# A change to a kernel

A Trainium2 kernel in raw Bass. Each change is traced through the code before it is run; then its result is given, and at the end why.

## The inputs

From the reference program:

~~~python
kernel_name = 'mk_seq_postln_d1_jaxref_r4_567ec6'
~~~

The reference program's inputs, by name, type and shape:

~~~text
L0_attn_x: float32 [16, 512, 256]
L0_attn_in_proj_w: float32 [1024, 256]
L0_attn_conv_w: float32 [512, 1, 4]
L0_attn_conv_b: float32 [512]
L0_attn_x_proj_w: float32 [48, 512]
L0_attn_dt_proj_w: float32 [512, 16]
L0_attn_dt_proj_b: float32 [512]
L0_attn_A_log: float32 [512, 16]
L0_attn_D: float32 [512]
L0_attn_out_proj_w: float32 [256, 512]
L0_attn_conv_b_w: float32 [512, 1, 4]
L0_attn_conv_b_b: float32 [512]
L0_attn_x_proj_b_w: float32 [48, 512]
L0_attn_dt_proj_b_w: float32 [512, 16]
L0_attn_dt_proj_b_b: float32 [512]
L0_attn_A_b_log: float32 [512, 16]
L0_attn_D_b: float32 [512]
L0_ffn_norm_g: float32 [256]
L0_ffn_norm_b: float32 [256]
L0_ffn_slot_g: float32 [256]
L0_ffn_slot_b: float32 [256]
L0_ffn_scale: float32 [1]
L0_ffn_slot_embeds: float32 [16, 64, 256]
L0_ffn_Wg: float32 [16, 256, 512]
L0_ffn_bg: float32 [16, 512]
L0_ffn_Wu: float32 [16, 256, 512]
L0_ffn_bu: float32 [16, 512]
L0_ffn_Wd: float32 [16, 512, 256]
L0_ffn_bd: float32 [16, 256]
~~~

## The kernel

This version passes the check below. Parts that the changes do not touch are left out, as marked.

~~~python
from contextlib import ExitStack
import math
import concourse.bass as bass
from concourse import mybir
F32 = mybir.dt.float32
I32 = mybir.dt.int32
ALU = mybir.AluOpType
ACT = mybir.ActivationFunctionType
AX_X = mybir.AxisListType.X
P = 128
LN_EPS = 1e-5
SCAN_EPS = 1e-12
# ... lines 13 to 20 left out
NORM_STEPS = 2 + 3 + 3 * 3 + 1
# ... lines 22 to 50 left out
NORM_LINKS = NORM_STEPS - 1
def norm_steps(dve, link, src, dst, stats, mv, rstd, tmp, done):
    for k in range(NORM_STEPS):
        norm_step(dve, k, link, src, dst, stats, mv, rstd, tmp, done)
# ... lines 55 to 88 left out
def slot_tiles(table):
    anchors = [s for s, slot in enumerate(table) if slot in EARLIEST]
    tiles = []
    for s, slot in enumerate(table):
        first = max(a for a in anchors if a <= s)
        after = min([a for a in anchors if a > s], default=first)
        tile = EARLIEST[table[first]]
        if after > first:
            hold = [HOLD[kind] for kind, _ in table[first:after]]
# ... lines 98 to 105 stand in the diff
    B, L, DM = x.shape
    DI = in_wT.shape[1] // 2
    NDIR = dt_wT.shape[0]
    N = A_log.shape[-1]
    R = dt_wT.shape[1] - 1 - N
    KC = conv_w.shape[-1]
    KM, KI, LT = DM // P, DI // P, L // P
    S = slot_e.shape[0]
    E = sT_scr.shape[0]
    SE = S // E
    BIAS_ROW, C_ROW, XR = R + N, 64, x_wT.shape[-1]
    ST = S // P
    HS = 512
    PAD = KC - 1
    PAIRS = KI // 2
# ... lines 121 to 132 stand in the diff
    FR = 2
    VR = 6
    Y_LAG = 10
# ... lines 136 to 173 left out
    with ExitStack() as ctx:
        def sb(name, shape):
            return ctx.enter_context(nc.sbuf_tensor(name, shape, F32))
        def sem(name):
            return ctx.enter_context(nc.semaphore(name))
        y_ps = ctx.enter_context(nc.psum_tensor("y_ps", [P, 2, 512], F32))
        e_ps = ctx.enter_context(nc.psum_tensor("e_ps", [P, 2, 2, 512], F32))
        side = ctx.enter_context(nc.psum_tensor("side", [P, 2, 512], F32))
        w_in = sb("w_in", [P, KM, 2 * DI])
        b_conv_half = sb("b_conv_half", [P, NDIR, KI])
        w_x = sb("w_x", [P, NDIR, KI, XR])
        w_dt = sb("w_dt", [BIAS_ROW + 1, NDIR, DI])
        w_out = sb("w_out", [P, KI, DM])
# ... lines 187 to 189 left out
        guard_bias, one, cut = (consts[:, k:k + 1] for k in range(3))
        ident = sb("ident", [P, P])
        conv_diag = sb("conv_diag", [P, NDIR, KI, KC, P])
        d_diag = sb("d_diag", [P, NDIR, KI, P])
        seT = sb("seT", [P, KM, S])
        g_col, b_col = sb("g_col", [P, KM]), sb("b_col", [P, KM])
        xT_t = sb("xT_t", [P, KM, L])
# ... lines 197 to 204 left out
        x1 = sb("x1", [P, LT, DM])
        xn = sb("xn", [P, LT, DM])
        xnT = sb("xnT", [P, KM, L])
        stats, mv = sb("stats", [P, LT, 6]), sb("mv", [P, LT, 2])
        norm_t, idle = sb("norm_t", [P, 8, 2, LT]), consts[:, 3:4]
        rstd, tmp, var, shift = (norm_t[:, k] for k in range(4))
        slope, offset, three_halves = (norm_t[:, k] for k in range(4, 7))
        minus_mean, minus_one = norm_t[:, 7, 0], norm_t[:, 7, 1]
        sg_bc, sb_bc = xn[:, 0], xn[:, 1]
# ... lines 214 to 217 left out
        g_ring = sb("g_ring", [P, 3, 2, L])
        se = g_ring[:, 0:2].rearrange("p a b (c d) -> p (a b c) d", d=DM)
        f_ring = sb("f_ring", [P, FR, 2, L])
        z_ring = sb("z_ring", [P, 3, 2, L])
        v_ring = sb("v_ring", [P, VR, 2, L])
        v_own = sb("v_own", [P, 4, 2, L])
# ... lines 224 to 227 left out
        w_conv = row_t[:, 128:128 + NDIR * KI * KC].rearrange("p (d a b) -> p d a b", d=NDIR, a=KI)
        d_skip = row_t[:, 256:256 + NDIR * KI].rearrange("p (d a) -> p d a", d=NDIR)
        se_rstd, se_tmp = row_t[:, 8 * ST:9 * ST], row_t[:, 9 * ST:10 * ST]
        scale_bc = row_t[:, 10 * ST:10 * ST + 1]
        rowT_ring = sb("rowT_ring", [P, 2, L])
        disp_ring = sb("disp_ring", [P, 2, L])
        dispT_ring = sb("dispT_ring", [P, 2, L])
# ... lines 235 to 240 stand in the diff
        side_done = sem("side_done")
        side_free = [sem(f"side_free{q}") for q in range(2)]
        tanh_done = sem("tanh_done")
        half_done = sem("half_done")
        rsum_done, dtu_done, cut_done = sem("rsum_done"), sem("dtu_done"), sem("cut_done")
        e_done, f_done, g_done, scan_done, z_done = (
            sem(n) for n in ("e_done", "f_done", "g_done", "scan_done", "z_done"))
        v_pool, v_dve, v_used = sem("v_pool"), sem("v_dve"), sem("v_used")
        y_gated = sem("y_gated")
        chain, stats_done, mv_done, var_done, log_done, rough_done, rstd_chain, rstd_done, x1_done, xn_normed = (
            sem(n) for n in ("chain", "stats_done", "mv_done", "var_done", "log_done", "rough_done", "rstd_chain", "rstd_done", "x1_done", "xn_normed"))
        rmax_done, prob_done, rinv_done = sem("rmax_done"), sem("prob_done"), sem("rinv_done")
        cmax_done, cinv_done, disp_done = sem("cmax_done"), sem("cinv_done"), sem("disp_done")
        x1_stored, rinv_stored = sem("x1_stored"), sem("rinv_stored")
        b_loaded = [sem(f"b_loaded{k}") for k in range(3)]
# ... lines 256 to 262 stand in the diff
                if mode == "loop":
                    self.slot0 = b * SLOTS + len(PRO)
                    self.half0 = b * (SLOTS // 2)
# ... lines 266 to 274 left out
            def done(self, s):
# ... lines 276 to 295 left out
            def nth(self, s, kinds):
                loop = [r for r in range(SLOTS) if TABLE[r][0] in kinds]
                pro = [r for r in PRO if r in loop]
                if self.mode == "pro":
                    return pro.index(s) + 1
                return self.b * len(loop) + (len(pro) + loop.index(s) + 1)
# ... lines 302 to 320 stand in the diff
                row = bass.ds(at.seq(s), 1) if at.mode == "loop" else slice(0, 1)
                sp.wait_ge(side_free[at.bank(s)], at.freed(s))
                dst = bc_scr[1:][row, d].rearrange("o m l -> (o m) l")
                sp.dma_start(dst[0:N], xdbl[d][R:R + N]).then_inc(bc_stored[d], 16)
                sp.dma_start(dst[N:2 * N], xdbl[d][C_ROW:C_ROW + N]).then_inc(bc_stored[d], 16)
# ... lines 326 to 334 left out
            def stored(b, gi):
# ... lines 336 to 434 left out
            for q in range(2):
                sp.wait_ge(rowT_stored[q], ((B + 1) * 4 + 1) * 16)
                sp.wait_ge(sT_stored[q], ((B + 1) * 4 + 1) * KM * 16)
            for k in range(3):
                sp.wait_ge(b_loaded[k], (B * RING.count(k) + RING[:B_AHEAD].count(k)) * 16)
                sp.wait_ge(c_loaded[k], (B * RING.count(k) + RING[:C_AHEAD].count(k)) * 16)
        def both(row):
            return row.broadcast_to([P, 2, L])
# ... lines 443 to 448 stand in the diff
                d, i = int(TABLE[s][0][-1]), TABLE[s][1]
                for j in (s - 1, s):
                    pool.wait_ge(side_free[at.bank(j)], at.freed(j))
                pool.tensor_tensor(dtu[d][:], dt[d][:], u[d][:, i - 1:i + 1, PAD:], ALU.mult).then_inc(dtu_done, 1)
            def cut_chunks(at, s):
# ... lines 454 to 456 left out
                pool.tensor_tensor(dt[d][:, 1, 0:1] if d == 0 else dt[d][:, 0, L - 1:L], one, cut,
                                   ALU.mult).then_inc(cut_done, 1)
# ... lines 459 to 467 left out
            def times_c(b, i):
                k = RING[i % STEPS]
                pool.wait_ge(c_loaded[k], b * (RING.count(k) * 16) + (RING[:i].count(k) + 1) * 16)
                pool.wait_ge(z_done, b * STEPS + (i + 1 + CR))
                pool.wait_ge(v_used, b * TILES + (2 * (same_slot_before(i) + 1) + CR))
                pool.tensor_tensor(v_slot(i), z_ring[:, k], both(c_ring[:, k:k + 1]), ALU.mult).then_inc(v_pool, 1)
# ... lines 474 to 476 left out
            def rstds(now):
                pool.wait_ge(rough_done, now + 1)
                refine_rstds(pool, rstd_chain, now * RSTD_LINKS + 2, minus_mean, rstd, tmp, var, shift, three_halves, rstd_done)
            pro = At("pro", None, pool)
            for s in PRO:
                if TABLE[s] == ("dt0", 1):
                    dtu_of_pair(pro, s)
                    cut_chunks(pro, s)
            for gi in range(G_AHEAD):
                inputs(0, gi)
            for b in range(0, B, 1):
                at = At("loop", b, pool)
                for i in range(STEPS):
                    inputs(b, i + G_AHEAD)
# ... lines 491 to 502 left out
            variances(B)
            rstds(B)
        @block.scalar
# ... lines 506 to 516 stand in the diff
                d = int(kind[-1]) if kind[-1] in "01" else None
                if lag == (3 if kind in ("conv0", "conv1") else 2) and kind not in ("out", "cols"):
                    act.wait_ge(side_done, at.done(s))
                    if kind == "in0":
                        if i % 2 == 0 and at.mode == "loop":
                            act.wait_ge(dtu_done, at.now * (NDIR * PAIRS) + (part(1, i) + 1))
                        act.activation(xf_pad[:, i, PAD:], src, ACT.Copy).then_inc(free, 1)
                    elif kind == "res":
                        act.activation(res_gate[:, i], src, ACT.Tanh).then_inc(tanh_done, 1)
                    elif kind in ("conv0", "conv1"):
                        bias = b_conv_half[:, d, i:i + 1]
                        act.activation(u[d][:, i, PAD:], src, ACT.Identity, scale=0.5, bias=bias).then_inc(half_done, 1)
                        act.wait_ge(half_done, at.nth(s, ("conv0", "conv1")))
                        act.activation(src, src, ACT.Tanh, scale=0.5, bias=bias).then_inc(tanh_done, 1)
                    elif kind in ("x0", "x1"):
# ... lines 532 to 535 left out
                        act.activation(xdbl[d][C_ROW:C_ROW + N], c_rows if d == 0 else c_rows[:, ::-1], ACT.Copy,
                                       scale=0.5).then_inc(free, 1)
# ... lines 538 to 575 left out
            def normalize(now):
# ... lines 577 to 582 left out
                for t in range(LT):
                    ins = act.activation(x1[:, t], x1[:, t], ACT.Identity, scale=rstd[:, 0, t:t + 1],
                                         bias=shift[:, 0, t:t + 1])
                ins.then_inc(x1_done, 1)
            def decay(b, gi, h):
# ... lines 588 to 596 left out
                act.activation(e_ps[:, i % 2, h], dt[d][:, h], ACT.Exp, scale=a_neg[:, d, c, n:n + 1]).then_inc(e_done, 1)
            def guard(b, gi, h):
                i = gi % STEPS
                d, c, n = dir_of(2 * i), chunk_of(2 * i + h), state_of(2 * i)
                if i % N == 0 and h == 0:
                    act.wait_ge(rsum_done, b * (NDIR * PAIRS) + (gi // N + 1))
                if h == 0:
                    act.wait_ge(z_done, b * STEPS + (gi - FR + 1 + CR))
# ... lines 605 to 613 stand in the diff
            for b in range(0, B, 1):
                at = At("loop", b, act)
                for t in range(TILES):
# ... lines 617 to 619 left out
                        rough_rstds(b)
                    if t == APPLY_TILE:
                        normalize(b)
# ... lines 623 to 634 stand in the diff
            dve.memset(one, 1.0)
            dve.memset(cut, CUT)
            dve.memset(border[:, 0:L - 1], 1.0)
# ... lines 638 to 644 left out
            dve.memset(minus_one, -1.0)
            for pad in u:
                dve.memset(pad[:, :, 0:PAD], 0.0)
# ... lines 648 to 662 stand in the diff
                ins.then_inc(chain, 1)
                dve.wait_ge(chain, links[0])
            norm_steps(dve, link, se, se, se_stats, se_mv, se_rstd, se_tmp, se_normed)
            dve.wait_ge(se_normed, 1)
            for t in range(ST):
                ins = dve.tensor_tensor(se[:, t], se[:, t], sg_bc, ALU.mult)
            link(ins)
            for t in range(ST):
# ... lines 671 to 684 stand in the diff
            dve.tensor_scalar(a_neg[:], a_neg[:], A_LEAST, -1.0, ALU.max, ALU.mult).then_inc(const_done, 1)
            dve.wait_ge(const_done, 1)
            def side_step(at, s, lag):
                kind, i = TABLE[s]
                src, free = side[:, at.bank(s)], side_free[at.bank(s)]
                if kind == "out" and lag == 2:
                    if i == 0:
                        dve.wait_ge(x_loaded, at.seq(s) * 16 + 16)
                    dve.wait_ge(side_done, at.done(s))
                    both_t = x1[:, 2 * i:2 * i + 2]
                    dve.tensor_tensor(both_t, src.rearrange("p (a b) -> p a b", a=2), both_t, ALU.add).then_inc(free, 1)
# ... lines 696 to 733 left out
            def norm_stats(at):
# ... lines 735 to 737 left out
                for t in range(LT):
                    ins = dve.bn_stats(stats[:, t], x1[:, t])
                ins.then_inc(stats_done, 1)
            def norm_mean_var(at):
                dve.wait_ge(stats_done, at.now + 1)
                dve.memset(idle, 0.0)
                for t in range(LT):
                    ins = dve.bn_aggr(mv[:, t], stats[:, t])
                ins.then_inc(mv_done, 1)
            def y_gate(at, b, p):
                for i in (2 * p, 2 * p + 1):
                    s = TABLE.index(("res", i))
                    dve.wait_ge(side_free[at.bank(s)], at.freed(s, 1 if p == 0 else 1 - SLOTS // 2))
                dve.wait_ge(v_used, b * TILES + ((TILES // PAIRS if p == 0 else 0) + CR))
# ... lines 752 to 760 stand in the diff
                    e = e_ps[:, i % 2].rearrange("p a b -> p (a b)")
                    g = g_ring[:, RING[i]].rearrange("p a b -> p (a b)")
                    if dir_of(2 * i) == 1:
# ... lines 764 to 766 left out
                    dve.tensor_tensor_scan(e, e, g, 0.0, ALU.mult, ALU.add).then_inc(scan_done, 1)
# ... lines 768 to 783 left out
                for t in range(TILES):
# ... lines 785 to 795 left out
                    for s in range(SLOTS):
                        side_step(at, s, t - tile_of[s])
                    if t % 2 == 1 and on_dve(i):
# ... lines 799 to 823 stand in the diff
                bank = side[:, at.bank(s)]
                def read(kind, i):
                    other = TABLE.index((kind, i))
# ... lines 827 to 833 left out
                if kind in ("in0", "res"):
# ... lines 835 to 837 left out
                    for k in range(KM):
                        mm = pe.matmul(bank, w_in[:, k, m * P:(m + 1) * P], xT_t[:, k], start=(k == 0), stop=(k == KM - 1))
# ... lines 840 to 888 left out
                elif kind == "colsT":
                    pe.wait_ge(disp_done, at.seq(s) * ST + (i + 1))
                    for t in range(LT):
                        mm = pe.transpose(bank[:, t * P:(t + 1) * P], disp_ring[:, i % 2, t * P:(t + 1) * P], ident[:])
                elif kind == "slots":
                    read("colsT", i)
                    for k in range(KM):
                        for t in range(LT):
                            mm = pe.matmul(bank[:, k * P:(k + 1) * P], xn[:, t, k * P:(k + 1) * P],
                                           dispT_ring[:, i % 2, t * P:(t + 1) * P], start=(t == 0), stop=(t == LT - 1))
                mm.then_inc(side_done, 1)
            def add_state(b, t):
# ... lines 901 to 907 left out
                        pe.wait_ge(y_gated, b * PAIRS + (t // (TILES // PAIRS) + 1))
                v = v_slot(i)[:, t % 2]
                pe.matmul(y_ps[:, t % 2], ident[:], v, start=(t % (TILES // PAIRS) < 2),
# ... lines 911 to 917 stand in the diff
                    add_state(b, turn - Y_LAG)
                    for d, q, pair in SKIPS.get(turn, ()):
                        pe.matmul(y_ps[:, q], d_diag[:, d, 2 * pair + q], u[d][:, 2 * pair + q, PAD:],
# ... lines 921 to 924 left out
            for turn in range(Y_LAG):
                add_state(B, turn - Y_LAG)
# ... lines 927 to 933 stand in the diff
    SE = ROWS // (B + 1)
    ROWS = B * SE
    KF = F // P
    NT = min(512, ROWS)
# ... lines 938 to 951 stand in the diff
        bd_bc = [sb(f"x_bd{q}", [P, DO]) for q in range(2)]
        xT = [sb(f"x_xT{q}", [P, KM, ROWS]) for q in range(2)]
# ... lines 954 to 1133 stand in the diff
    N = a["A_log"].shape[-1]
    E, DM, F = a["Wg"].shape
    S = a["slots"].shape[0]
    x1 = nc.dram_tensor("x1_scr", (B + 1, L, DM), F32).ap()
    pT = nc.dram_tensor("pT_scr", (B + 1, P, S // P, L), F32).ap()
    rinv = nc.dram_tensor("rinv_scr", (B + 1, P, L // P), F32).ap()
    sT = nc.dram_tensor("sT_scr", (E, DM // P, P, (B + 1) * (S // E)), F32).ap()
    eo = nc.dram_tensor("eo_scr", (B, S, DM), F32).ap()
    bc = nc.dram_tensor("bc_scr", (B + 2, 2, 2 * N, L), F32).ap()
# ... lines 1143 to 1150 stand in the diff
    from concourse.bass_utils import run_bass_kernel_spmd
    at = {k.split("_", 2)[2]: np.asarray(v) for k, v in inputs.items() if k.startswith("L0_attn_")}
    ff = {k.split("_", 2)[2]: np.asarray(v) for k, v in inputs.items() if k.startswith("L0_ffn_")}
# ... lines 1154 to 1189 left out
~~~

## The check

Each version is built for the chip and then run in the instruction-level simulator with its race detector on. The run must end, and the outputs must be finite and agree with the reference within bounds. A version can fail by a data race, a semaphore race, a deadlock, NaN or inf, wrong values, a read of memory that it has not written, or a refusal by the build. The simulator fills memory that was never written with NaN and refuses most reads of bytes that still belong to an earlier tile.

## Change 1, to the kernel above

~~~diff
--- before.py
+++ after.py
@@ -98,8 +98,8 @@
             tile += int((EARLIEST[table[after]] - tile) * sum(hold[:s - first]) / sum(hold))
         tiles.append(max([tile] + tiles[-1:] + [t + 2 for t in tiles[-2:-1]]))
     return tiles
-AHEAD = tuple((kind, i) for kind in ("in0", "conv0", "conv1") for i in range(4)) + (
-    ("x0", 0), ("x1", 0), ("dt0", 0), ("dt0", 1))
+AHEAD = tuple((kind, i) for kind in ("in0", "conv0") for i in range(4)) + (
+    ("x0", 0), ("conv1", 0), ("dt0", 0), ("dt0", 1)) + tuple(("conv1", i) for i in range(1, 4)) + (("x1", 0),)
 EPILOGUE = ("out", "xnT", "rows", "cols", "rowsT", "colsT", "slots")
 def sequence_stage(nc, xT, x, in_wT, conv_w, conv_b, x_wT, dt_wT, A_log, D, out_wT,
                    slot_e, slot_g, slot_b, scale, norm_g, norm_b, bc_scr, x1_scr, pT_scr, rinv_scr, sT_scr):
@@ -121,12 +121,14 @@
     SEG = 2 * N
     TILES = NDIR * PAIRS * SEG
     assert L == 512 and KI == 4 and KM == 2 and LT == 4 and S == 2 * HS and N == 16
+    LAGS = 6
     STEPS = TILES // 2
     TABLE = timetable()
     SLOTS = len(TABLE)
-    PRO = [s for s, slot in enumerate(TABLE) if slot in AHEAD]
+    PRO = [TABLE.index(slot) for slot in AHEAD]
     EPI = [s for s, (k, _) in enumerate(TABLE) if k in EPILOGUE]
     tile_of = slot_tiles(TABLE)
+    EPI_NORM = EPI.index(TABLE.index(("out", 1))) + 3
     SKIPS = {16: ((0, 0, 0),), 20: ((0, 1, 0),), 24: ((1, 0, 0),), 28: ((1, 1, 0),),
              76: ((0, 0, 1),), 77: ((0, 1, 1),), 78: ((1, 0, 1),), 79: ((1, 1, 1),)}
     CR = 256
@@ -235,6 +237,7 @@
         sT_ring = sb("sT_ring", [P, 2, KM, P])
         w_loaded, ident_done, init_done, const_done, a_exp_done = (
             sem(n) for n in ("w_loaded", "ident_done", "init_done", "const_done", "a_exp_done"))
+        se_loaded, diag_done, v_cleared = sem("se_loaded"), sem("diag_done"), sem("v_cleared")
         se_normed, se_done, seT_ps, seT_done = sem("se_normed"), sem("se_done"), sem("seT_ps"), sem("seT_done")
         xT_loaded, x_loaded = sem("xT_loaded"), sem("x_loaded")
         bc_stored = [sem(f"bc_stored{d}") for d in range(NDIR)]
@@ -256,7 +259,7 @@
         c_loaded = [sem(f"c_loaded{k}") for k in range(3)]
         rowT_stored = [sem(f"rowT_stored{k}") for k in range(2)]
         sT_stored = [sem(f"sT_stored{k}") for k in range(2)]
-        NW = 14
+        NW, NSE = 10, 4
         class At:
             def __init__(self, mode, b, eng):
                 self.mode, self.b = mode, b
@@ -302,19 +305,19 @@
         block = ctx.enter_context(nc.Block())
         @block.sync
         def _(sp):
+            sp.dma_start(se, slot_e.rearrange("(t p) d -> p t d", p=P)).then_inc(se_loaded, 16)
+            for dst, src in ((sg_bc, slot_g), (sb_bc, slot_b), (scale_bc, scale)):
+                sp.dma_start(dst, src.rearrange("(o n) -> o n", o=1).broadcast_to([P, src.shape[0]])).then_inc(se_loaded, 16)
+            sp.dma_start(xT_t[:], xT[0].rearrange("(k p) l -> p k l", p=P)).then_inc(xT_loaded, 16)
             sp.dma_start(w_in[:], in_wT.rearrange("(k p) n -> p k n", p=P)).then_inc(w_loaded, 16)
-            sp.dma_start(w_out[:], out_wT.rearrange("(k p) n -> p k n", p=P)).then_inc(w_loaded, 16)
-            sp.dma_start(w_dt[:], dt_wT.rearrange("d r n -> r d n")).then_inc(w_loaded, 16)
             for dst, src in ((w_conv, conv_w), (d_skip, D)):
                 sp.dma_start(dst, src).then_inc(w_loaded, 16)
             for dst, src in ((b_conv_half, conv_b), (w_x, x_wT), (a_neg, A_log)):
                 sp.dma_start(dst[:], src).then_inc(w_loaded, 16)
-            for dst, src in ((sg_bc, slot_g), (sb_bc, slot_b), (scale_bc, scale)):
-                sp.dma_start(dst, src.rearrange("(o n) -> o n", o=1).broadcast_to([P, src.shape[0]])).then_inc(w_loaded, 16)
+            sp.dma_start(w_dt[:], dt_wT.rearrange("d r n -> r d n")).then_inc(w_loaded, 16)
+            sp.dma_start(w_out[:], out_wT.rearrange("(k p) n -> p k n", p=P)).then_inc(w_loaded, 16)
             for dst, src in ((g_col, norm_g), (b_col, norm_b)):
                 sp.dma_start(dst[:], src).then_inc(w_loaded, 16)
-            sp.dma_start(se, slot_e.rearrange("(t p) d -> p t d", p=P)).then_inc(w_loaded, 16)
-            sp.dma_start(xT_t[:], xT[0].rearrange("(k p) l -> p k l", p=P)).then_inc(xT_loaded, 16)
             sp.dma_start(x1[:], x[0].rearrange("(t p) d -> p t d", p=P)).then_inc(x_loaded, 16)
             def store_bc(at, d):
                 s = TABLE.index((f"x{d}", 0))
@@ -443,6 +446,8 @@
         @block.gpsimd
         def _(pool):
             make_identity(pool, ident, ident_done)
+            pool.memset(v_ring[:], 0.0).then_inc(v_cleared, 1)
+            pool.memset(v_own[:], 0.0).then_inc(v_cleared, 1)
             pool.sem_inc(v_pool, CR)
             pool.sem_inc(g_done, CR)
             def dtu_of_pair(at, s):
@@ -506,11 +511,7 @@
         def _(act):
             act.wait_ge(w_loaded, 16 * NW)
             act.activation(a_neg[:], a_neg[:], ACT.Exp).then_inc(a_exp_done, 1)
-            for k in range(KM):
-                for h in range(2):
-                    act.wait_ge(seT_ps, k * 2 + h + 1)
-                    act.activation(seT[:, k, h * HS:(h + 1) * HS], side[:, h], ACT.Copy).then_inc(seT_done, 1)
-            act.wait_ge(const_done, 1)
+            act.wait_ge(diag_done, 1)
             def side_step(at, s, lag):
                 kind, i = TABLE[s]
                 src, free = side[:, at.bank(s)], side_free[at.bank(s)]
@@ -605,9 +606,15 @@
                 act.activation(f_ring[:, i % FR, h], rsum[d][:, h], ACT.Tanh,
                                scale=a_neg_half[:, d, c, n:n + 1], bias=guard_bias).then_inc(f_done, 1)
             pro = At("pro", None, act)
-            for s in PRO:
-                for lag in range(2, 13):
-                    side_step(pro, s, lag)
+            for turn in range(len(PRO) + LAGS):
+                for k, s in enumerate(PRO):
+                    side_step(pro, s, turn - k)
+            for k in range(KM):
+                for h in range(2):
+                    act.wait_ge(seT_ps, k * 2 + h + 1)
+                    act.activation(seT[:, k, h * HS:(h + 1) * HS], e_ps[:, k, h], ACT.Copy).then_inc(seT_done, 1)
+            act.wait_ge(seT_done, 4)
+            act.wait_ge(const_done, 1)
             for h in range(2):
                 decay(0, 0, h)
                 guard(0, 0, h)
@@ -623,12 +630,12 @@
                     for s in range(SLOTS):
                         side_step(at, s, t - tile_of[s])
             epi = At("epi", None, act)
-            for s in EPI:
-                if TABLE[s] == ("xnT", 0):
+            for turn in range(len(EPI) + LAGS):
+                if turn == EPI_NORM:
                     rough_rstds(B)
                     normalize(B)
-                for lag in range(2, 13):
-                    side_step(epi, s, lag)
+                for k, s in enumerate(EPI):
+                    side_step(epi, s, turn - k)
         @block.vector
         def _(dve):
             dve.memset(guard_bias, HALF_NEG_LN_EPS)
@@ -648,15 +655,12 @@
             for rows in xdbl:
                 dve.memset(rows[:], 1.0)
             dve.memset(res_gate[:], 0.0)
-            dve.memset(v_ring[:], 0.0)
-            dve.memset(v_own[:], 0.0)
             dve.memset(y_ps[:], 0.0).then_inc(init_done, 1)
             for sem_, n in ((side_free[0], CR), (side_free[1], CR), (scan_done, CR), (z_done, CR), (v_dve, CR),
                             (x1_done, CR), (xn_normed, CR), (rinv_done, CR)):
                 dve.sem_inc(sem_, n)
             dve.wait_ge(init_done, 1)
-            dve.wait_ge(w_loaded, 16 * NW)
-            dve.wait_ge(ident_done, 2)
+            dve.wait_ge(se_loaded, 16 * NSE)
             links = [0]
             def link(ins):
                 links[0] += 1
@@ -671,14 +675,18 @@
                 ins = dve.tensor_tensor(se[:, t], se[:, t], sb_bc, ALU.add)
             link(ins)
             dve.tensor_scalar(se, se, scale_bc, None, ALU.mult).then_inc(se_done, 1)
-            LINKS0 = links[0]
+            dve.wait_ge(w_loaded, 16 * NW)
+            dve.wait_ge(ident_done, 2)
             dve.tensor_scalar(b_conv_half[:], b_conv_half[:], 0.5, None, ALU.mult)
-            dve.tensor_scalar(w_in[:, :, DI:], w_in[:, :, DI:], 0.5, None, ALU.mult)
+            for d in range(NDIR):
+                for c in range(KI):
+                    for k in range(KC):
+                        ins = dve.tensor_scalar(conv_diag[:, d, c, k], ident[:], w_conv[:, d, c, k:k + 1], None, ALU.mult)
+                    ins.then_inc(diag_done, 1)
             for d in range(NDIR):
                 for c in range(KI):
                     dve.tensor_scalar(d_diag[:, d, c], ident[:], d_skip[:, d, c:c + 1], None, ALU.mult)
-                    for k in range(KC):
-                        dve.tensor_scalar(conv_diag[:, d, c, k], ident[:], w_conv[:, d, c, k:k + 1], None, ALU.mult)
+            dve.tensor_scalar(w_in[:, :, DI:], w_in[:, :, DI:], 0.5, None, ALU.mult)
             dve.wait_ge(a_exp_done, 1)
             dve.tensor_scalar(a_neg_half[:], a_neg[:], A_LEAST, -0.5, ALU.max, ALU.mult).then_inc(init_done, 1)
             dve.wait_ge(init_done, 2)
@@ -752,9 +760,9 @@
                 pair = slice(2 * p, 2 * p + 2)
                 dve.tensor_tensor(yg[:, pair], y_ps[:], res_gate[:, pair], ALU.mult).then_inc(y_gated, 1)
             pro = At("pro", None, dve)
-            for s in PRO:
-                for lag in range(2, 13):
-                    side_step(pro, s, lag)
+            for turn in range(len(PRO) + LAGS):
+                for k, s in enumerate(PRO):
+                    side_step(pro, s, turn - k)
             for b in range(0, B, 1):
                 at = At("loop", b, dve)
                 def scan(i):
@@ -799,25 +807,16 @@
                         times_c(i)
             epi = At("epi", None, dve)
             y_gate(epi, B, 1)
-            for s in EPI:
-                if TABLE[s] == ("xnT", 0):
+            for turn in range(len(EPI) + LAGS):
+                if turn == EPI_NORM:
                     norm_stats(epi)
                     norm_mean_var(epi)
-                for lag in range(2, 13):
-                    side_step(epi, s, lag)
+                for k, s in enumerate(EPI):
+                    side_step(epi, s, turn - k)
         @block.tensor
         def _(pe):
             pe.wait_ge(ident_done, 2)
-            pe.wait_ge(se_done, 1)
-            for k in range(KM):
-                for h in range(2):
-                    if k > 0:
-                        pe.wait_ge(seT_done, h + 1)
-                    for t in range(4):
-                        mm = pe.transpose(side[:, h, t * P:(t + 1) * P], se[:, h * 4 + t, k * P:(k + 1) * P], ident[:])
-                    mm.then_inc(seT_ps, 1)
-            pe.wait_ge(seT_done, 4)
-            pe.wait_ge(const_done, 1)
+            pe.wait_ge(w_loaded, 16 * NW)
             pe.sem_inc(v_used, CR - Y_LAG)
             def fill(at, s):
                 kind, i = TABLE[s]
@@ -911,7 +910,18 @@
                           stop=True, skip_group_check=True).then_inc(v_used, 1)
             pro = At("pro", None, pe)
             for s in PRO:
+                if TABLE[s][0] in ("conv0", "conv1"):
+                    pe.wait_ge(diag_done, int(TABLE[s][0][-1]) * KI + TABLE[s][1] + 1)
                 fill(pro, s)
+            pe.wait_ge(se_done, 1)
+            for k in range(KM):
+                for h in range(2):
+                    for t in range(4):
+                        mm = pe.transpose(e_ps[:, k, h, t * P:(t + 1) * P], se[:, h * 4 + t, k * P:(k + 1) * P], ident[:])
+                    mm.then_inc(seT_ps, 1)
+            pe.wait_ge(seT_done, 4)
+            pe.wait_ge(const_done, 1)
+            pe.wait_ge(v_cleared, 2)
             for b in range(0, B, 1):
                 at = At("loop", b, pe)
                 for turn in range(TILES):
@@ -927,7 +937,7 @@
             epi = At("epi", None, pe)
             for s in EPI:
                 fill(epi, s)
-def expert_stage(nc, sT_scr, Wg, bg, Wu, bu, Wd, bd, eo_scr):
+def expert_merge_stage(nc, sT_scr, Wg, bg, Wu, bu, Wd, bd, pT_scr, rinv_scr, x1_scr, eo_scr, out):
     E, KM, _, ROWS = sT_scr.shape
     F, DO = Wd.shape[1:]
     B = eo_scr.shape[0]
@@ -938,14 +948,16 @@
     HALVES, RT = ROWS // NT, ROWS // P
     UNITS = HALVES * KF
     NB = P // SE
+    _, _, ST, L = pT_scr.shape
+    LT = L // P
+    SLOTS = 5
     with ExitStack() as ctx:
         def sb(name, shape):
             return ctx.enter_context(nc.sbuf_tensor(name, shape, F32))
         def sem(name):
             return ctx.enter_context(nc.semaphore("x_" + name))
-        gate_ps = ctx.enter_context(nc.psum_tensor("x_gate", [P, 2, 512], F32))
-        up_ps = ctx.enter_context(nc.psum_tensor("x_up", [P, 2, 512], F32))
-        down_ps = ctx.enter_context(nc.psum_tensor("x_down", [P, 4, 512], F32))
+        ps = ctx.enter_context(nc.psum_tensor("x_ps", [P, 8, 512], F32))
+        gate_ps, up_ps, down_ps = ps[:, 0:2], ps[:, 2:4], ps[:, 4:8]
         wg = [sb(f"x_wg{q}", [P, KM, F]) for q in range(2)]
         wu = [sb(f"x_wu{q}", [P, KM, F]) for q in range(2)]
         wd = [sb(f"x_wd{q}", [P, KF, DO]) for q in range(2)]
@@ -954,180 +966,172 @@
         bg_t = [sb(f"x_bg{q}", [P, KF]) for q in range(2)]
         bu_t = [sb(f"x_bu{q}", [P, KF]) for q in range(2)]
         act_t = sb("x_act", [P, 4, NT])
-        hT = [sb(f"x_hT{q}", [P, KF, ROWS]) for q in range(2)]
+        hT = sb("x_hT", [P, KF, ROWS])
         eo = [sb(f"x_eo{q}", [P, RT, DO]) for q in range(2)]
+        pT = [sb(f"m_pT{k}", [P, ST, L]) for k in range(SLOTS)]
+        x1 = [sb(f"m_x1{k}", [P, LT, DO]) for k in range(SLOTS)]
+        rinv = [sb(f"m_rinv{k}", [P, LT]) for k in range(SLOTS)]
+        me = [sb(f"m_eo{q}", [P, ST, DO]) for q in range(2)]
+        y = sb("m_y", [P, LT, DO])
+        out_t = [xT[q][:].rearrange("p k (t d) -> p (k t) d", d=DO)[:, 0:LT] for q in range(2)]
+        stats, mv = sb("m_stats", [P, LT, 6]), sb("m_mv", [P, LT, 2])
+        rstd, tmp = sb("m_rstd", [P, LT]), sb("m_tmp", [P, LT])
         in_loaded = [sem(f"in_loaded{q}") for q in range(2)]
         gate_done, up_done, act_done, h_done = sem("gate_done"), sem("up_done"), sem("act_done"), sem("h_done")
         down_done, eo_done = sem("down_done"), sem("eo_done")
         eo_stored = [sem(f"eo_stored{q}") for q in range(2)]
+        p_loaded = [sem(f"p_loaded{k}") for k in range(SLOTS)]
+        me_loaded = [sem(f"me_loaded{q}") for q in range(2)]
+        acc_done, y_done, chain, out_done = sem("acc_done"), sem("y_done"), sem("chain"), sem("out_done")
+        stored = [sem(f"stored{q}") for q in range(2)]
         LOADS = 7
         block = ctx.enter_context(nc.Block())
         @block.sync
         def _(sp):
-            def load(e, q):
-                one = bass.ds(e, 1)
-                sp.wait_ge(eo_done, e * RT)
-                sp.dma_start(xT[q][:], sT_scr[one, :, :, SE:].rearrange("o k p r -> p (o k) r")).then_inc(in_loaded[q], 16)
-                sp.dma_start(wg[q][:], Wg[one].rearrange("o (k p) f -> p (o k) f", p=P)).then_inc(in_loaded[q], 16)
-                sp.dma_start(wu[q][:], Wu[one].rearrange("o (k p) f -> p (o k) f", p=P)).then_inc(in_loaded[q], 16)
-                sp.dma_start(wd[q][:], Wd[one].rearrange("o (k p) f -> p (o k) f", p=P)).then_inc(in_loaded[q], 16)
-                sp.dma_start(bd_bc[q][:], bd[one].broadcast_to([P, DO])).then_inc(in_loaded[q], 16)
-                sp.dma_start(bg_t[q][:], bg[one].rearrange("o p k -> (o p) k")).then_inc(in_loaded[q], 16)
-                sp.dma_start(bu_t[q][:], bu[one].rearrange("o p k -> (o p) k")).then_inc(in_loaded[q], 16)
-            def store(e, q):
-                sp.wait_ge(eo_done, (e + 2) * RT)
+            def load(e):
+                q = e % 2
+                if e >= 2:
+                    sp.wait_ge(eo_done, (e - 1) * RT)
+                sp.dma_start(xT[q][:], sT_scr[e, :, :, SE:].rearrange("k p r -> p k r")).then_inc(in_loaded[q], 16)
+                sp.dma_start(wg[q][:], Wg[e].rearrange("(k p) f -> p k f", p=P)).then_inc(in_loaded[q], 16)
+                sp.dma_start(wu[q][:], Wu[e].rearrange("(k p) f -> p k f", p=P)).then_inc(in_loaded[q], 16)
+                sp.dma_start(wd[q][:], Wd[e].rearrange("(k p) f -> p k f", p=P)).then_inc(in_loaded[q], 16)
+                sp.dma_start(bd_bc[q][:], bd[e:e + 1].broadcast_to([P, DO])).then_inc(in_loaded[q], 16)
+                sp.dma_start(bg_t[q][:], bg[e]).then_inc(in_loaded[q], 16)
+                sp.dma_start(bu_t[q][:], bu[e]).then_inc(in_loaded[q], 16)
+            def store(e):
+                q = e % 2
+                sp.wait_ge(eo_done, (e + 1) * RT)
                 for n in range(NB):
-                    dst = eo_scr.rearrange("(t n) (e s) o -> e n s t o", n=NB, s=SE)[bass.ds(e, 1), n]
-                    sp.dma_start(dst.rearrange("e s t o -> (e s) t o"),
-                                 eo[q][n * SE:(n + 1) * SE]).then_inc(eo_stored[q], 16)
+                    dst = eo_scr.rearrange("(t n) (e s) o -> e n s t o", n=NB, s=SE)[e, n]
+                    sp.dma_start(dst, eo[q][n * SE:(n + 1) * SE]).then_inc(eo_stored[q], 16)
+            def load_merge(b):
+                k = b % SLOTS
+                if b >= SLOTS:
+                    sp.wait_ge(out_done, b - SLOTS + 1)
+                sp.dma_start(pT[k][:], pT_scr[b + 1]).then_inc(p_loaded[k], 16)
+                sp.dma_start(x1[k][:], x1_scr[b + 1].rearrange("(t p) d -> p t d", p=P)).then_inc(p_loaded[k], 16)
+                sp.dma_start(rinv[k][:], rinv_scr[b + 1]).then_inc(p_loaded[k], 16)
+            def load_eo(b, s0, s1):
+                q = b % 2
+                if b >= 2:
+                    sp.wait_ge(acc_done, (b - 1) * LT)
+                sp.dma_start(me[q][:, s0:s1], eo_scr[b, s0 * P:s1 * P].rearrange("(t p) d -> p t d", p=P)).then_inc(
+                    me_loaded[q], 16)
+            def store_out(b):
+                sp.wait_ge(out_done, b + 1)
+                sp.dma_start(out[b].rearrange("(t p) d -> p t d", p=P), out_t[b % 2]).then_inc(stored[b % 2], 16)
+            def stored_by(e):
+                for q in range(2):
+                    sp.wait_ge(eo_stored[q], len(range(q, e + 1, 2)) * NB * 16)
+            load(0)
+            for e in range(E):
+                if e + 1 < E:
+                    load(e + 1)
+                if e % 2 == 0 and e // 2 - 1 in range(SLOTS):
+                    load_merge(e // 2 - 1)
+                store(e)
+                if e == E - 2:
+                    stored_by(E - 3)
+                    for b in range(2):
+                        load_eo(b, 0, ST - 1)
+            stored_by(E - 1)
+            for b in range(2):
+                load_eo(b, ST - 1, ST)
+            for b in range(B):
+                if b >= 2:
+                    load_eo(b, 0, ST)
+                if b >= 1 and b - 1 + SLOTS < B:
+                    load_merge(b - 1 + SLOTS)
+                if b >= 1:
+                    store_out(b - 1)
+            store_out(B - 1)
             for q in range(2):
-                sp.sem_inc(eo_stored[q], NB * 16)
-            load(0, 0)
-            for e in range(0, E - 2, 2):
-                load(e + 1, 1)
-                store(e, 0)
-                load(e + 2, 0)
-                store(e + 1, 1)
-            load(E - 1, 1)
-            store(E - 2, 0)
-            store(E - 1, 1)
-            for q in range(2):
-                sp.wait_ge(eo_stored[q], (E // 2 + 1) * NB * 16)
+                sp.wait_ge(stored[q], len(range(q, B, 2)) * 16)
         @block.scalar
         def _(act):
-            for e2 in range(0, E // 2, 1):
-                for q in range(2):
-                    for i in range(UNITS):
-                        c, done = i % KF, q * UNITS + i + 1
-                        act.wait_ge(gate_done, e2 * (2 * UNITS) + done)
-                        act.wait_ge(h_done, e2 * (2 * UNITS) + done)
-                        act.activation(act_t[:, i % 4], gate_ps[:, i % 2, 0:NT], ACT.Gelu,
-                                       bias=bg_t[q][:, c:c + 1]).then_inc(act_done, 1)
+            for e in range(E):
+                q = e % 2
+                for i in range(UNITS):
+                    c, n = i % KF, e * UNITS + i
+                    act.wait_ge(gate_done, n + 1)
+                    if n >= 4:
+                        act.wait_ge(h_done, n - 3)
+                    act.activation(act_t[:, n % 4], gate_ps[:, n % 2, 0:NT], ACT.Gelu,
+                                   bias=bg_t[q][:, c:c + 1]).then_inc(act_done, 1)
         @block.vector
         def _(dve):
-            dve.sem_inc(h_done, 4)
-            dve.sem_inc(eo_done, RT)
-            for e2 in range(0, E // 2, 1):
-                for q in range(2):
-                    dve.wait_ge(in_loaded[q], (e2 + 1) * (LOADS * 16))
-                    for i in range(UNITS):
-                        c, r, done = i % KF, i // KF, q * UNITS + i + 1
-                        dve.wait_ge(up_done, e2 * (2 * UNITS) + done)
-                        dve.wait_ge(act_done, e2 * (2 * UNITS) + done)
-                        dve.scalar_tensor_tensor(out=hT[q][:, c, r * NT:(r + 1) * NT], in0=up_ps[:, i % 2, 0:NT],
-                                                 scalar=bu_t[q][:, c:c + 1],
-                                                 in1=act_t[:, i % 4], op0=ALU.add, op1=ALU.mult).then_inc(h_done, 1)
-                    dve.wait_ge(eo_stored[q], (e2 + 1) * (NB * 16))
-                    for t in range(RT):
-                        dve.wait_ge(down_done, e2 * (2 * RT) + (q * RT + t + 1))
-                        dve.tensor_tensor(eo[q][:, t], down_ps[:, t % 4, 0:DO], bd_bc[q][:], ALU.add).then_inc(eo_done, 1)
+            for e in range(E):
+                q = e % 2
+                dve.wait_ge(in_loaded[q], (e // 2 + 1) * (LOADS * 16))
+                for i in range(UNITS):
+                    c, r, n = i % KF, i // KF, e * UNITS + i
+                    dve.wait_ge(up_done, n + 1)
+                    dve.wait_ge(act_done, n + 1)
+                    dve.scalar_tensor_tensor(out=hT[:, c, r * NT:(r + 1) * NT], in0=up_ps[:, n % 2, 0:NT],
+                                             scalar=bu_t[q][:, c:c + 1],
+                                             in1=act_t[:, n % 4], op0=ALU.add, op1=ALU.mult).then_inc(h_done, 1)
+                if e >= 2:
+                    dve.wait_ge(eo_stored[q], (e // 2) * (NB * 16))
+                for t in range(RT):
+                    dve.wait_ge(down_done, e * RT + t + 1)
+                    dve.tensor_tensor(eo[q][:, t], down_ps[:, t % 4, 0:DO], bd_bc[q][:], ALU.add).then_inc(eo_done, 1)
+            links = [0]
+            def link(ins):
+                links[0] += 1
+                ins.then_inc(chain, 1)
+                dve.wait_ge(chain, links[0])
+            for b in range(B):
+                q, k = b % 2, b % SLOTS
+                if b >= 1:
+                    dve.wait_ge(out_done, b)
+                dve.wait_ge(p_loaded[k], (b // SLOTS + 1) * (3 * 16))
+                for t in range(LT):
+                    dve.wait_ge(acc_done, b * LT + t + 1)
+                    dve.scalar_tensor_tensor(out=y[:, t], in0=ps[:, q * LT + t, 0:DO], scalar=rinv[k][:, t:t + 1],
+                                             in1=x1[k][:, t], op0=ALU.mult, op1=ALU.add).then_inc(y_done, 1)
+                dve.wait_ge(y_done, (b + 1) * LT)
+                if b >= 2:
+                    dve.wait_ge(stored[q], (b // 2) * 16)
+                norm_steps(dve, link, y, out_t[q], stats, mv, rstd, tmp, out_done)
         @block.tensor
         def _(pe):
-            for e2 in range(0, E // 2, 1):
-                for q in range(2):
-                    pe.wait_ge(in_loaded[q], (e2 + 1) * (LOADS * 16))
-                    for i in range(UNITS):
-                        c, r, done = i % KF, i // KF, q * UNITS + i + 1
-                        pe.wait_ge(h_done, e2 * (2 * UNITS) + (done + 2))
-                        for k in range(KM):
-                            mm = pe.matmul(gate_ps[:, i % 2, 0:NT], wg[q][:, k, c * P:(c + 1) * P],
-                                           xT[q][:, k, r * NT:(r + 1) * NT], start=(k == 0), stop=(k == KM - 1))
-                        mm.then_inc(gate_done, 1)
-                        for k in range(KM):
-                            mm = pe.matmul(up_ps[:, i % 2, 0:NT], wu[q][:, k, c * P:(c + 1) * P],
-                                           xT[q][:, k, r * NT:(r + 1) * NT], start=(k == 0), stop=(k == KM - 1))
-                        mm.then_inc(up_done, 1)
-                    for t in range(RT):
-                        half = t * P // NT + 1
-                        pe.wait_ge(h_done, e2 * (2 * UNITS) + (q * UNITS + half * KF + 4))
-                        pe.wait_ge(eo_done, e2 * (2 * RT) + (q * RT + t - 3 + RT))
-                        for c in range(KF):
-                            mm = pe.matmul(down_ps[:, t % 4, 0:DO], hT[q][:, c, t * P:(t + 1) * P], wd[q][:, c],
-                                           start=(c == 0), stop=(c == KF - 1))
-                        mm.then_inc(down_done, 1)
-def merge_stage(nc, pT_scr, rinv_scr, x1_scr, eo_scr, out):
-    _, _, ST, L = pT_scr.shape
-    B, _, DM = out.shape
-    LT = L // P
-    with ExitStack() as ctx:
-        def sb(name, shape):
-            return ctx.enter_context(nc.sbuf_tensor(name, shape, F32))
-        def sem(name):
-            return ctx.enter_context(nc.semaphore("m_" + name))
-        acc = ctx.enter_context(nc.psum_tensor("m_acc", [P, 2, LT, 512], F32))
-        pT = [sb(f"m_pT{q}", [P, ST, L]) for q in range(2)]
-        eo = [sb(f"m_eo{q}", [P, ST, DM]) for q in range(2)]
-        x1 = [sb(f"m_x1{q}", [P, LT, DM]) for q in range(2)]
-        rinv = [sb(f"m_rinv{q}", [P, LT]) for q in range(2)]
-        y = sb("m_y", [P, LT, DM])
-        out_t = [sb(f"m_out{q}", [P, LT, DM]) for q in range(2)]
-        stats, mv = sb("m_stats", [P, LT, 6]), sb("m_mv", [P, LT, 2])
-        rstd, tmp = sb("m_rstd", [P, LT]), sb("m_tmp", [P, LT])
-        in_loaded = [sem(f"in_loaded{q}") for q in range(2)]
-        acc_done, y_done, chain, out_done = sem("acc_done"), sem("y_done"), sem("chain"), sem("out_done")
-        stored = [sem(f"stored{q}") for q in range(2)]
-        block = ctx.enter_context(nc.Block())
-        @block.sync
-        def _(sp):
-            def load(b, q):
-                one = bass.ds(b, 1)
-                row = bass.ds(b + 1, 1)
-                sp.wait_ge(out_done, b)
-                sp.dma_start(pT[q][:], pT_scr[row].rearrange("o p t l -> (o p) t l")).then_inc(in_loaded[q], 16)
-                sp.dma_start(eo[q][:], eo_scr[one].rearrange("o (t p) d -> p (o t) d", p=P)).then_inc(in_loaded[q], 16)
-                sp.dma_start(x1[q][:], x1_scr[row].rearrange("o (t p) d -> p (o t) d", p=P)).then_inc(in_loaded[q], 16)
-                sp.dma_start(rinv[q][:], rinv_scr[row].rearrange("o p t -> (o p) t")).then_inc(in_loaded[q], 16)
-            def store(b, q):
-                sp.wait_ge(out_done, b + 2)
-                sp.dma_start(out[bass.ds(b, 1)].rearrange("o (t p) d -> p (o t) d", p=P), out_t[q][:]).then_inc(stored[q], 16)
-            for q in range(2):
-                sp.sem_inc(stored[q], 16)
-            load(0, 0)
-            if B > 2:
-                for b in range(0, B - 2, 2):
-                    load(b + 1, 1)
-                    store(b, 0)
-                    load(b + 2, 0)
-                    store(b + 1, 1)
-            load(B - 1, 1)
-            store(B - 2, 0)
-            store(B - 1, 1)
-            for q in range(2):
-                sp.wait_ge(stored[q], (B // 2 + 1) * 16)
-        @block.vector
-        def _(dve):
-            PER = NORM_LINKS
-            dve.sem_inc(out_done, 1)
-            dve.sem_inc(y_done, 2 * LT)
-            for b2 in range(0, B // 2, 1):
-                for q in range(2):
-                    count = [q * PER]
-                    def link(ins):
-                        count[0] += 1
-                        ins.then_inc(chain, 1)
-                        dve.wait_ge(chain, b2 * (2 * PER) + count[0])
-                    dve.wait_ge(out_done, b2 * 2 + (q + 1))
-                    dve.wait_ge(in_loaded[q], (b2 + 1) * (4 * 16))
-                    for t in range(LT):
-                        i = q * LT + t + 1
-                        dve.wait_ge(acc_done, b2 * (2 * LT) + i)
-                        dve.scalar_tensor_tensor(out=y[:, t], in0=acc[:, q, t, 0:DM], scalar=rinv[q][:, t:t + 1],
-                                                 in1=x1[q][:, t], op0=ALU.mult, op1=ALU.add).then_inc(y_done, 1)
-                    dve.wait_ge(y_done, (b2 + 1) * (2 * LT) + (q + 1) * LT)
-                    dve.wait_ge(stored[q], (b2 + 1) * 16)
-                    norm_steps(dve, link, y, out_t[q], stats, mv, rstd, tmp, out_done)
-                    assert count[0] == (q + 1) * PER
-        @block.tensor
-        def _(pe):
-            for b2 in range(0, B // 2, 1):
-                for q in range(2):
-                    pe.wait_ge(in_loaded[q], (b2 + 1) * (4 * 16))
-                    pe.wait_ge(y_done, (b2 + 1) * (2 * LT))
-                    for t in range(LT):
-                        for s in range(ST):
-                            mm = pe.matmul(acc[:, q, t, 0:DM], pT[q][:, s, t * P:(t + 1) * P], eo[q][:, s],
-                                           start=(s == 0), stop=(s == ST - 1))
-                        mm.then_inc(acc_done, 1)
+            for e in range(E):
+                q = e % 2
+                pe.wait_ge(in_loaded[q], (e // 2 + 1) * (LOADS * 16))
+                for i in range(UNITS):
+                    c, r, n = i % KF, i // KF, e * UNITS + i
+                    if n >= 2:
+                        pe.wait_ge(h_done, n - 1)
+                    for k in range(KM):
+                        mm = pe.matmul(gate_ps[:, n % 2, 0:NT], wg[q][:, k, c * P:(c + 1) * P],
+                                       xT[q][:, k, r * NT:(r + 1) * NT], start=(k == 0), stop=(k == KM - 1))
+                    mm.then_inc(gate_done, 1)
+                    for k in range(KM):
+                        mm = pe.matmul(up_ps[:, n % 2, 0:NT], wu[q][:, k, c * P:(c + 1) * P],
+                                       xT[q][:, k, r * NT:(r + 1) * NT], start=(k == 0), stop=(k == KM - 1))
+                    mm.then_inc(up_done, 1)
+                for t in range(RT):
+                    half = t * P // NT + 1
+                    pe.wait_ge(h_done, e * UNITS + half * KF)
+                    if e * RT + t >= 4:
+                        pe.wait_ge(eo_done, e * RT + t - 3)
+                    for c in range(KF):
+                        mm = pe.matmul(down_ps[:, t % 4, 0:DO], hT[:, c, t * P:(t + 1) * P], wd[q][:, c],
+                                       start=(c == 0), stop=(c == KF - 1))
+                    mm.then_inc(down_done, 1)
+            pe.wait_ge(eo_done, E * RT)
+            for b in range(B):
+                q, k = b % 2, b % SLOTS
+                pe.wait_ge(p_loaded[k], (b // SLOTS + 1) * (3 * 16))
+                pe.wait_ge(me_loaded[q], 32 if b < 2 else 32 + b // 2 * 16)
+                if b >= 2:
+                    pe.wait_ge(y_done, (b - 1) * LT)
+                for t in range(LT):
+                    for s in range(ST):
+                        mm = pe.matmul(ps[:, q * LT + t, 0:DO], pT[k][:, s, t * P:(t + 1) * P], me[q][:, s],
+                                       start=(s == 0), stop=(s == ST - 1))
+                    mm.then_inc(acc_done, 1)
 def build(nc, a, out):
     x = a["x"]
     B, L, DM = x.shape
@@ -1143,8 +1147,7 @@
     sequence_stage(nc, a["x_T"], x, a["in_proj_T"], a["conv_w"], a["conv_b"], a["x_proj_T"], a["dt_proj_T"],
                    a["A_log"], a["D"], a["out_proj_T"], a["slots"], a["slot_g"], a["slot_b"],
                    a["scale"], a["norm_g"], a["norm_b"], bc, x1, pT, rinv, sT)
-    expert_stage(nc, sT, a["Wg"], a["bg"], a["Wu"], a["bu"], a["Wd"], a["bd"], eo)
-    merge_stage(nc, pT, rinv, x1, eo, out)
+    expert_merge_stage(nc, sT, a["Wg"], a["bg"], a["Wu"], a["bu"], a["Wd"], a["bd"], pT, rinv, x1, eo, out)
 def kernel(**inputs):
     import numpy as np
     import concourse.bacc as bacc
~~~

### Trace

1. The hunks in order.
 - AHEAD: conv1 1..3 and x1 now follow dt0. PRO takes that order; LAGS = 6 and EPI_NORM are new.
 - Semaphores se_loaded, diag_done and v_cleared are added. NW goes 14 to 10, with NSE = 4. The DMA order changes.
 - Pool clears v_ring and v_own instead of DVE.
 - ACT first waits on diag_done. Its seT copies move behind the prologue and read e_ps instead of side.
 - The prologue and epilogue loops on ACT and DVE become skewed by turn.
 - DVE waits on se_loaded, then later on w_loaded. The diagonals are reordered.
 - PE moves the se transposes from before the prologue fills to after them, into e_ps.
 - The expert and merge stages fuse: PSUM x_ps[8], five pT/x1/rinv slots, one hT, and out_t inside xT.

2. Load counts. On w_loaded: w_in 1, w_conv and d_skip 3, then b_conv_half, w_x and a_neg 6, w_dt 7, w_out 8, g_col and b_col 10. On se_loaded: se, sg_bc, sb_bc, scale_bc = 4. Both waits ask for the full sum, so partial DMA increments cannot meet them early.

3. Constants. Could a prologue fill use an unready diagonal? PE waits `int(kind[-1]) * KI + i + 1`: conv0 0 asks 1, conv0 3 asks 4, conv1 3 asks 8. DVE increments once per (d, c), giving the same numbers. Prologue in0 reads the half of w_in below DI, and only `w_in[:, :, DI:]` is scaled later. ACT starts at diag_done 1; b_conv_half scaling and the visible pad memsets precede that increment on DVE.

4. The prologue order. In the new PRO, x0 has index 8, conv1 0 index 9, dt0 0 and 1 indices 10 and 11, conv1 1..3 12..14, x1 15. ACT and DVE run 22 turns; slot 15 gets lag 6 on turn 21. Bank and count formulas (`done`, `bank`, `freed`) are in lines left out. The printed lines show no contradiction there.

5. e_ps as transpose target. Four regions (k, h) each have their own bank, and ACT copies each after `seT_ps >= k*2+h+1`. ACT waits seT_done 4 before decay writes e_ps, and PE also waits for 4. The later users of e_ps come through e_done. Closed.

6. The source of those transposes deserves the same check. `se = g_ring[:, 0:2].rearrange(...)`: 2*2*512 = 2048 floats per partition, equal to ST*DM = 8*256, so se fills ring slots 0 and 1 completely. Who next writes g_ring? DVE scans with `g = g_ring[:, RING[i]]`; Pool owns g_done (`pool.sem_inc(g_done, CR)`) and runs `inputs(0, gi)` for G_AHEAD values before its loop. The body of inputs is left out, but the scan operand's producer is on this queue.

7. Old order for these accesses: PE transposed all of se, waited seT_done 4 and const_done, then filled the prologue. Pool's dtu_of_pair waits side_free of the dt0 slots, which depends on PE having filled dt0, hence on the transposes being complete. That chain protected se from inputs.

8. New order: PE fills in0, conv0, x0, conv1 0, dt0 0, dt0 1, then conv1 1..3 and x1, and only then does `pe.wait_ge(se_done, 1)` and the 16 transposes of `se[:, h*4+t, ...]`. Pool's dt0 waits are met once slots 10 and 11 are consumed. Its next items are dtu, cut_chunks and inputs(0, 0). Pool's only visible new instructions are the two memsets; it gains no wait on seT_ps or seT_done. Even the first step, RING[0], is one of slots 0..2, and steps beyond it reach the others.

9. Could another chain order them? If B rows must pass through bc_scr, SP stores them after `side_free` of x0, and perhaps of x1. Release of x1 proves its matmuls done, but PE's transposes come after that fill, so the store and reload say nothing about them. dtu_done and the initial scan_done credit also come from engines that do not wait on the transposes. DVE's own reads of se end at se_done, which protects only DVE. The DMA delay may make the transposes usually win, but delay is not an ordering. The Trainium skill's overview says engines run in parallel and synchronise only through semaphores. No printed line closes this; a Pool write to g_ring and a PE read of se are unordered.

10. v_ring and v_own clear. PE's first add_state waits v_cleared 2. DVE's first v_own write follows a scan that needs g_done from Pool, issued behind both memsets. Pool's own later v writes wait for `z_done`, which DVE raises only after a scan that needs that same `g_done`. No fault found here.

11. Expert part. With one hT, DVE's writes for e+1 follow its eo drains of e, each after down_done. Gate bank n%2 is reused after h_done n-1, meaning unit n-2. At e = E-2, stored_by(E-3) waits eo_stored[0] while store(E-2) is already adding. Could that mix increments? DVE waited for E-4's full count before writing eo for E-2, and store(E-2) waited on that eo_done, so E-4 had landed. Closed.

12. Merge part. Early load_eo covers all but the last 128 rows, and the second load lifts me_loaded to 32; b = 2 asks 48. ps banks q*4..q*4+3 are reused after y_done (b-1)*LT, and the first use follows eo_done E*RT. out_t overwrites xT only after acc_done, later than every expert matmul. stored gates it from b = 2. The SBUF total needs F, E and B; it is not formed here.

13. Weighing: the fused stage's counts agree. The moved transposes lost the ordering against the reuse of g_ring by Pool, which can begin once the prologue rows are ready. The residual doubt is an unseen wait in inputs. The forecast is a data race on se / g_ring slots 0 and 1 in the sequence stage's prologue, met before the expert stage.

Verdict before the run: it fails with a data race (chance of passing: 35 in 100).

### Result

The version failed with a data race.

~~~text
RaceCondition: Single-core race (core 0)
WRITE(g_ring) without proper synchronization with prior op READ(g_ring) which is PE instruction #51, but this WRITE is only synchronized with PE instructions through #50.
Prior Instruction I-32191 :  PE Matmult wait:S[se_done]>=1 out=[dt.float32@e_ps_set:[[2048, 128], [1, 128]]] in=[dt.float32@ident_set:[[128, 128], [1, 128]], dt.float32@g_ring_set:[[3072, 128], [1, 128]]] start_tensor_calc=True stop_tensor_calc=True is_transpose=True tile_size=(128, 128) tile_position=(0, 0) 
Current Instruction I-5207 :  PL TensorTensor wait:S[scan_done]>=253 out=[dt.float32@g_ring_set:[[3072, 128], [1, 1024]]] in=[dt.float32@dtu0_set:[[1024, 128], [1, 1024]], dt.float32@b_ring_set:[[1536, 128], [0, 2], [1, 512]]] op=AluOpType.mult  update:S[g_done]++1
  Fil
~~~

## Trying a fix

Step 8 found it. PE #51, reading `g_ring` after `se_done`>=1, is the first `se` transpose; Pool's write, which waits `scan_done`>=253 and updates `g_done`, covers PE only through #50. Pool needs all four `seT_ps` increments before `inputs`.

~~~diff
--- before.py
+++ after.py
@@ -488,4 +488,5 @@
                     dtu_of_pair(pro, s)
                     cut_chunks(pro, s)
+            pool.wait_ge(seT_ps, 2 * KM)
             for gi in range(G_AHEAD):
                 inputs(0, gi)
~~~

The fourth `seT_ps` increment follows all 16 transposes in PE order, so every Pool write to `g_ring` comes after the reads of `se`. Pool has by then issued the prologue dtu and cut work, and the transposes need only `se_done` and the prologue fills, so no cycle is seen. The count is exactly KM * 2 = 4. The risk left is a hidden second fault in the skewed loops or the fused stage. Chance of passing: 77 in 100.

The patched version passed the check.

The run confirms that the wait orders Pool's ring writes behind the `se` reads; it was not run on a chip. This cures the race with one added wait and keeps the moved transposes. It gives up Pool's chance to start `inputs` while PE still transposes. No other printed place shows the slip.

## Why change 1 failed

The deciding rule is the Trainium skill overview's: engines run in parallel and synchronise only through semaphores. In the earlier passing kernel all transposes preceded the fills, so Pool's `side_free` waits in `dtu_of_pair` implied them.

On a chip Pool could overwrite `se` before PE reads it and spoil `seT`; how often was not run.

The trace in hindsight. The trace's forecast was right, and its cause is the real one. Steps 6 to 9 decided it.

Step 1 is false in "ACT first waits on diag_done": `act.wait_ge(w_loaded, 16 * NW)` and the `a_neg` Exp still come before it.

Step 13 left a possible unseen wait in `inputs`; the message settles that none covers the first transpose. Steps 4, 5 and 10 rest partly on left-out lines (`done`, `bank`, `freed`, the `e_ps` users, the `g_done` wait before the scan). The trace named no second fault, and none showed: the patched version keeps the skewed loops and the fused stage, and it passed.

To carry over. When a change moves an engine's reads of a setup buffer that overlays a ring to a later point, find each engine's first write to the shared bytes and check that a chain of waits still orders it after the last moved read.
